# A change to a kernel

A Trainium2 kernel in raw Bass. Each change is traced through the code before it is run; then its result is given, and at the end why.

## The inputs

From the reference program:

~~~python
kernel_name = 'mk_gnn_ffn_d1_gnn_r32_45f451'
~~~

The reference program's inputs, by name, type and shape:

~~~text
x: float32 [3125, 256]
src: int32 [50000]
dst: int32 [50000]
edge_weight: float32 [50000]
L0_gnn_W1: float32 [256, 256]
L0_gnn_b1: float32 [256]
L0_gnn_W2: float32 [256, 256]
L0_gnn_b2: float32 [256]
L0_gnn_eps: float32 [1]
L0_gnn_offset: float32 [256]
L0_gnn_scale: float32 [256]
L0_ffn_Wr: float32 [256, 8]
L0_ffn_br: float32 [8]
L0_ffn_ln_g: float32 [8, 256]
L0_ffn_ln_b: float32 [8, 256]
L0_ffn_W1: float32 [8, 256, 1024]
L0_ffn_b1: float32 [8, 1024]
L0_ffn_W2: float32 [8, 1024, 256]
L0_ffn_b2: float32 [8, 256]
~~~

## The kernel

This version passes the check below. Parts that the changes do not touch are left out, as marked.

~~~python
from contextlib import ExitStack
import numpy as np
import concourse.bass as bass
from concourse import mybir
ALU = mybir.AluOpType
ACT = mybir.ActivationFunctionType
AX_X = mybir.AxisListType.X
F32 = mybir.dt.float32
F16 = mybir.dt.float16
BF16 = mybir.dt.bfloat16
I32 = mybir.dt.int32
U32 = mybir.dt.uint32
P = 128
def moe_gnn_program(nc, x, src, dst, edge_weight, gW1, gb1, gW2, gb2, geps, goffset, gscale,
                    Wr, br, ln_g, ln_b, W1, b1, W2, b2, sum_d):
    N, D = x.shape
    E = src.shape[0]
    NE, _, H = W1.shape
    KC, HC = D // P, H // P
    NT = (N + P - 1) // P
    LAST = N - (NT - 1) * P
    NB = NT
    EC = (E + P - 1) // P
    EFULL = E // P
    EREST = E - EFULL * P
    CH = (80, 104, 104, EC - 288)
    NCH = len(CH)
    HB = 8
    T0 = [sum(CH[:c]) for c in range(NCH)]
    SN = [-(-(C + NB - 1) // HB) * HB for C in CH]
    SB = [sum(SN[:c]) for c in range(NCH)]
    STEPS = sum(SN)
    CMAX = max(CH) + max(CH) % 2
    assert max(SN) <= P and all(t % HB == 0 for t in T0)
    RG = 20
    RING = 32
    LEAD = 2 * HB
    SWB = 3
    LAG = 5
    SR = 2 * HB
    PACK = 4
    KOFF = (NT // 2 + 1) * P
    BIG = float(1 << 20)
    SHIFT = 14
    LOW = 11
    XSCALE = 1024.0
    KTOP = 2
    LN_EPS, GNN_EPS = 1e-5, 1e-10
    RC = KTOP * NT
    FT = (N * KTOP + NE * (P - 1)) // P
    XR = 4
    FT += -FT % XR
    WSCALE = 32.0
    WE = 2 * KC * H
    assert WE == 2 * HC * D
    LATE = (4, 5, 6, 0, 1, 2, 7, 3)
    G = 5
    assert NT % G == 0
    xl_d = nc.dram_tensor("xl_d", (N, 2 * D), F16, kind="Internal").ap()
    xn_d = nc.dram_tensor("xn_d", (N + P, D), F32, kind="Internal").ap()
    biasrow_d = nc.dram_tensor("biasrow_d", (3, D), BF16, kind="Internal").ap()
    with ExitStack() as ctx:
        def sb(name, shape, dt):
            return ctx.enter_context(nc.sbuf_tensor(name, shape, dt))
        def sem(name):
            return ctx.enter_context(nc.semaphore(name))
        bank = [ctx.enter_context(nc.psum_tensor(f"bank{i}", [P, 512], F32)) for i in range(8)]
        Wall = sb("Wall", [P, 2 * NE * WE], F16)
        RA = sb("RA", [P, (NT + 1) * D], F32)
        RB = sb("RB", [P, NT * D], F32)
        gbuf = sb("gbuf", [P, 8, D], F32)
        stage = sb("stage", [P, KC * H], F32)
        W2BASE = NE * WE
        def f32view(t, at, n):
            return t[:, 2 * at:2 * (at + n)].bitcast(F32)
        def w2_part(e, a, part):
            pieces = Wall[:, W2BASE + e * WE + a * 2 * H:W2BASE + e * WE + (a + 1) * 2 * H]
            return pieces.rearrange("p (c two d) -> p c two d", two=2, d=D)[:, :, part, :]
        w2f = W2BASE // 2
        x_in = f32view(Wall, w2f, NT * D).rearrange("p (t d) -> p t d", d=D)
        x_parts = f32view(Wall, w2f + NT * D, NT * D).bitcast(F16).rearrange("p (t d) -> p t d", d=2 * D)
        ring = f32view(Wall, 2 * w2f - RING * D, RING * D).bitcast(F16)
        acc = RA[:, :].rearrange("p (t d) -> p t d", d=D)
        h2, xn = acc, acc
        x1 = RB[:, :].rearrange("p (t d) -> p t d", d=D)
        acc_odd = f32view(Wall, w2f, (NT + 1) * D)
        at = w2f + (NT + 1) * D
        gw1 = f32view(Wall, at, KC * D).rearrange("p (c n) -> p c n", c=KC)
        gw2 = f32view(Wall, at + KC * D, KC * D).rearrange("p (c n) -> p c n", c=KC)
        at += 2 * KC * D
        gb2_rows = f32view(Wall, at, D // 2).bitcast(BF16)[0:3, :]
        gsc_bc, gof_bc = gbuf[:, 6, :], gbuf[:, 7, :]
        assert at + D <= 2 * w2f - RING * D
        at = 0
# ... lines 95 to 114 left out
        PAY = 4
# ... lines 116 to 143 left out
        after = f32view(Wall, at, P).bitcast(F16)[0:NB, :]
# ... lines 145 to 169 left out
        SWF = SWB * HB * P
        TABF = STEPS + STEPS // PACK
        REPF = P
        XEARLY = (NT * D - SWF - TABF - REPF) // D
# ... lines 174 to 187 left out
        assert at <= NT * D
        stages = [stage[:, :], f32view(Wall, (NE - 1) * WE // 2, KC * H)]
        late_stages = [stage[:, :], f32view(Wall, w2f + (NE - 1) * WE // 2, KC * H)]
        def w2_staged(g, a):
            return late_stages[late_stage(g)][:, a * H:(a + 1) * H].rearrange("p (c d) -> p c d", d=D)
# ... lines 193 to 222 left out
        rstd = sb("rstd", [P, NT], F32)
        nmr = sb("nmr", [P, NT], F32)
# ... lines 225 to 239 left out
        def rslice(k, n):
            return rt[:, 200 * k:200 * k + n]
# ... lines 242 to 257 left out
        SCH = RC // 5
# ... lines 259 to 290 left out
        x_late = sem("x_late")
# ... lines 292 to 306 left out
        acc_sum = sem("acc_sum")
# ... lines 308 to 332 left out
        t_mm = sem("t_mm")
# ... lines 334 to 338 left out
        x_shift = sem("x_shift")
        centred = sem("centred")
        xn_coef = sem("xn_coef")
        norm_out = sem("norm_out")
# ... lines 343 to 371 left out
        FULL = (NT - 1) * P
        STORES = 16 * 2 * (NT // G + 1)
        def agg_out(n):
            return bank[1 + n // 2 % 3][:, n % 2 * D:(n % 2 + 1) * D]
        def groups(c):
            return (CH[c] + RG - 1) // RG
        def group_cols(c, k):
            return range(k * RG, min((k + 1) * RG, CH[c]))
        def sort_tick(c, k):
            return 1 + k * (CH[c] - 22) // CH[c + 1]
        def records_tick(c):
            return sort_tick(c, CH[c + 1] - 1) + 3
        def rank_ticks(c):
            n, whole = groups(c), CH[c - 2] if c > 1 else CH[0] - HB + 5
            gap = 3 if whole > 60 else 2
            m = gap * n
            names = ("total", "start", "base", "ends", "codes", "row", "spread", "place", "table", "take")
            ticks = (2, 4, 6, 9, 12, 15, 16, 18, 20, 23) if whole > 60 else (2, 3, 4, 5, 6, 7, 8, 9, 10, 11)
            at = dict(gap=gap, **{name: m + tick for name, tick in zip(names, ticks)})
            every = (whole - 6 - at["take"]) // n
            at.update(every=every, words=at["take"] + every * (n - 1) + 2)
            assert at["words"] <= whole - 3 and at["take"] - at["place"] <= 2 * every
            return at
        def part_of(i, first, every, n):
            k, off = divmod(i - first, every)
            return k if off == 0 and 0 <= k < n else None
        CONV = [(e, a) for e in range(NE) for a in range(2)]
        CONV_LOAD = {e: e + e // (NE - 1) for e in range(NE)}
        CONV_AT = {6 + 6 * j: j for j in range(len(CONV))}
        assert max(CONV_AT) < CH[-1]
        def late_stage(g):
            return g % 2 if g < NE - 2 else 0
        def late_staged(g):
            n = sum(late_stage(j) == late_stage(g) for j in range(g + 1))
            return n if late_stage(g) else n + sum(load % 2 == 0 for load in CONV_LOAD.values())
        late_tick = lambda j: 8 + 16 * j // 13
        LATE_AT = {late_tick(j): j for j in range(2 * (len(LATE) - 1))}
        def late_load_tick(g):
            last = [j for j in range(g) if late_stage(j) == late_stage(g)]
            return late_tick(2 * last[-1] + 1) + 1 if last else 0
        @block.sync
        def _(sp):
# ... lines 414 to 441 left out
            zrow = zero_h[:, :].bitcast(F32)
            for rows in (xn_d, sum_d):
                for h in range(KC):
                    sp.dma_start(rows[N:N + P, h * P:(h + 1) * P], zrow).then_inc(spare_zeroed, 16)
            sp.wait_ge(xl_stored, 16 * (NT // G + 1))
            sp.wait_ge(acc_set, NT // G)
            sp.dma_start(gw1, gW1.rearrange("(c p) n -> p c n", p=P)).then_inc(mlp_in, 16)
            sp.dma_start(gw2, gW2.rearrange("(c p) n -> p c n", p=P)).then_inc(mlp_in, 16)
            sp.dma_start(gsc_bc, gscale.partition_broadcast(P)).then_inc(mlp_in, 16)
            sp.dma_start(gof_bc, goffset.partition_broadcast(P)).then_inc(mlp_in, 16)
            sp.dma_start(x1[:, 0:XEARLY, :], x[0:XEARLY * P, :].rearrange("(t p) d -> p t d", p=P)).then_inc(x_early, 16)
            sp.wait_ge(gb2_ready, 1)
            sp.dma_start(biasrow_d.rearrange("k (p c) -> p k c", p=P), gb2parts[:, :, :]).then_inc(gb2_in, 16)
# ... lines 455 to 458 left out
            def load_w1(e, n):
                sp.dma_start(stages[n % 2].rearrange("p (c h) -> p c h", c=KC),
                             W1[e, :, :].rearrange("(c p) h -> p c h", p=P)).then_inc(staged[n % 2], 16)
            def load_w2(g):
                before = [j for j in range(g) if late_stage(j) == late_stage(g)]
                if late_stage(g) and not before:
                    sp.wait_ge(agg_added, STEPS)
                else:
                    sp.wait_ge(w_done, len(CONV) + (2 * (before[-1] + 1) if before else 0))
                sp.dma_start(late_stages[late_stage(g)].rearrange("p (c d) -> p c d", c=HC),
                             W2[LATE[g], :, :].rearrange("(c p) d -> p c d", p=P)).then_inc(staged_late[late_stage(g)], 16)
# ... lines 470 to 476 left out
            sp.wait_ge(x1_cleared, 1)
            sp.dma_start(x1[:, XEARLY:NT - 1, :], x[XEARLY * P:FULL, :].rearrange("(t p) d -> p t d", p=P)).then_inc(x_late, 16)
            sp.dma_start(x1[0:LAST, NT - 1, :], x[FULL:N, :]).then_inc(x_late, 16)
            def store_rows(g, rows, dst_d, ready):
                sp.wait_ge(ready, G * (g + 1))
                last = g == NT // G - 1
                full = G - 1 if last else G
                at = g * G * P
                sp.dma_start(dst_d[at:at + full * P, :].rearrange("(t p) d -> p t d", p=P),
                             rows[:, G * g:G * g + full, :]).then_inc(rows_stored, 16)
                if last:
                    sp.dma_start(dst_d[FULL:N, :], rows[0:LAST, NT - 1, :]).then_inc(rows_stored, 16)
            for n in range(NT + 3 * G):
                for g in range(1, len(LATE)):
                    if n == late_load_tick(g):
                        load_w2(g)
                if n >= 2 * G - 1 and (n + 1) % G == 0 and (n + 1) // G - 2 < NT // G:
                    store_rows((n + 1) // G - 2, x1, sum_d, x1_done)
                if n >= 2 * G + 2 and (n - 2) % G == 0 and (n - 2) // G - 2 < NT // G:
                    store_rows((n - 2) // G - 2, xn, xn_d, norm_out)
            sp.wait_ge(w_done, len(CONV) + 2 * len(LATE))
            sp.dma_start(b2_tab, b2.rearrange("e d -> (e d)").partition_broadcast(P)).then_inc(b2_in, 16)
# ... lines 499 to 501 left out
        def _(pool):
            steps = [0]
            def link(ins):
                steps[0] += 1
                ins.then_inc(pool_step, 1)
                pool.wait_ge(pool_step, steps[0])
# ... lines 508 to 548 left out
            link(pool.iota(iota_i[:, 0:2 * P], [[1, P], [0, 2]], base=P, channel_multiplier=0))
            link(pool.tensor_copy(rep, iota_i[:, 0:2 * P].rearrange("p (n c) -> p n c", c=2)))
            pool.memset(lane_h[:, EC:], 0.0)
            link(pool.memset(step_h[:, EC:], 0.0))
            pool.nop().then_inc(const_done, 1)
            link(pool.tensor_copy(own_rep, own_h.rearrange("p (b a) -> p b a", a=1).to_broadcast([N2, NB, RG])))
            link(pool.tensor_copy(blk_rep, iota_h[:, 0:NB].rearrange("p (b a) -> p b a", a=1).to_broadcast([P, NB, RG])))
            pool.nop().then_inc(const_done, 1)
            for n in range(NT + 1):
                if n < NT:
                    pool.wait_ge(hi_rows, n + 1)
                    pool.tensor_scalar(x_in[:, n, :], x_in[:, n, :], rstd[:, n:n + 1], nmr[:, n:n + 1], ALU.mult, ALU.add
                                       ).then_inc(xl_rows, 1)
                if n:
                    pool.wait_ge(xl_rows, n)
                    pool.tensor_tensor(x_parts[:, n - 1, D:2 * D], x_in[:, n - 1, :], x_parts[:, n - 1, 0:D], ALU.subtract
                                       ).then_inc(xl_done, 1)
            pool.memset(RA[:, :], 0.0).then_inc(acc_zeroed, 1)
            pool.wait_ge(xl_stored, 16 * (NT // G + 1))
            for c in range(NCH):
                pool.wait_ge(recs_taken, c + 1)
                for t in range(T0[c], T0[c] + CH[c]):
                    if t >= RING:
                        of = max(k for k in range(NCH) if T0[k] <= t - RING)
                        k = t - RING - T0[of]
                        pool.wait_ge(agg_mm, SB[of] + (SN[of] if k == CH[of] - 1 else k + NB))
                    pool.indirect_dma_start(
                        out=ring[:, t % RING * 2 * D:(t % RING + 1) * 2 * D], out_offset=None, in_=xl_d,
                        in_offset=bass.IndirectOffsetOnAxis(ap=rec_i[:, t:t + 1].bitcast(U32), axis=0),
                    ).then_inc(gathered[t % RING], 16)
            def shift(g):
                rows = x1[:, G * g:G * (g + 1), :]
                pool.tensor_tensor(rows, rows, gof_bc.rearrange("p (a d) -> p a d", a=1).to_broadcast([P, G, D]),
                                   ALU.add).then_inc(x_shift, 1)
            pool.wait_ge(mlp_in, 80)
            pool.wait_ge(x_early, 16)
            pool.wait_ge(agg_added, STEPS)
            for t in range(NT):
                pool.tensor_tensor(acc[:, t, :], acc[:, t, :], acc_odd[:, t * D:(t + 1) * D], ALU.add).then_inc(acc_sum, 1)
                if t >= 2 * G - 1 and (t + 1) % G == 0:
                    g = (t + 1) // G - 2
                    if g == XEARLY // G:
                        pool.wait_ge(x_late, 32)
                    shift(g)
            for g in range(NT // G - 1, NT // G):
                shift(g)
            for t in range(NT):
                pool.wait_ge(xn_coef, t // G + 1)
                pool.tensor_scalar(xn[:, t, :], x1[:, t, :], rstd[:, t:t + 1], nmr[:, t:t + 1],
                                   ALU.mult, ALU.add).then_inc(norm_out, 1)
            pool.wait_ge(pos_ready, 1)
            pool.wait_ge(rows_stored, STORES)
            for c in range(0, RC, 2):
                pool.tensor_scalar(slot_lo[:, c, :], iota_f[:, :], pos_lo[:, c:c + 1], None, ALU.is_equal
                                   ).then_inc(slot_lo_built, 1)
            pool.wait_ge(slots_ready, 1)
            pool.wait_ge(spare_zeroed, 64)
            def node_rows(t):
                return bass.IndirectOffsetOnAxis(ap=slot_tok[:, t:t + 1].bitcast(U32), axis=0)
            def gather(t):
                pool.indirect_dma_start(out=xs[t % XR], out_offset=None, in_=xn_d, in_offset=node_rows(t)
                                        ).then_inc(xs_in[t % XR], 16)
            for t in range(XR):
                gather(t)
            for t in range(FT):
                if t + XR < FT:
                    pool.wait_ge(ft_mm, 2 + t + 1)
                    gather(t + XR)
                pool.wait_ge(y_scaled, t + 1)
                if t:
                    pool.wait_ge(y_added[(t - 1) % 2], 16 * ((t - 1) // 2 + 1))
                    pool.sem_inc(y_free, 1)
                pool.indirect_dma_start(out=sum_d, out_offset=node_rows(t), in_=ysb[t % 2], in_offset=None,
                                        compute_op=ALU.add).then_inc(y_added[t % 2], 16)
        @block.tensor
        def _(pe):
            mm = nc.tensor.matmul
            pe.nop().then_inc(ft_mm, 2)
            pe.nop().then_inc(up_mm, 4)
            pe.nop().then_inc(down_mm, 2)
# ... lines 629 to 632 left out
            def column_counts(c, k):
                pe.wait_ge(oh_built, sum(groups(j) for j in range(c)) + k + 1)
                for t in group_cols(c, k):
                    m = mm(ranks[0:NB, t:t + 1], e_oh[c % 2][:, :, t], one_h[:, 0:1], start=True, stop=True)
                m.then_inc(col_counts, 1)
            def starts_of_blocks(c):
                pe.wait_ge(totals_ready, c + 1)
                mm(ranks[0:NB, 160:161], above[0:NB, 0:NB], incl[:, CH[c] - 1:CH[c]], start=True, stop=True).then_inc(block_starts, 1)
            def ends_of_pairs(c):
                pe.wait_ge(pairs_ready, c + 1)
                mm(ranks[0:NB, 164:165], upto[0:NB, 0:NB], pairs_n, start=True, stop=True).then_inc(pair_ends, 1)
            def row_of_codes(c):
                pe.wait_ge(codes_ready, c + 1)
                mm(ranks[0:1, 192:192 + SN[c]], down_h, sel[:, 0:SN[c]], start=True, stop=True)
                mm(ranks[0:1, 320:320 + SN[c]], delta_h, sel[:, 0:SN[c]], start=True, stop=True)
                mm(ranks[0:SN[c], 450:451], sel[:, 0:SN[c]], delta_h, start=True, stop=True).then_inc(code_row, 1)
            def places(c, k):
                n = sum(groups(j) for j in range(c)) + k
                cols = group_cols(c, k)
                w = len(cols) * NB
                pe.wait_ge(spread_built, n + 1)
                if n >= 2:
                    pe.wait_ge(place_taken, n - 1)
                o = bank[4 + n % 2][:, 0:w].rearrange("p (b t) -> p b t", b=NB)
                mm(o, above_big[:, :], e_oh[c % 2][:, :, cols[0]:cols[-1] + 1], start=True, stop=False)
                mm(o, unit_h, spread_d[n % 3][:, :, 0:len(cols)], start=False, stop=True).then_inc(place_mm, 1)
# ... lines 659 to 672 left out
            def sort_step(c, k):
                n, s = T0[c] + k, (T0[c] + k) % SR
                if n % HB == 0:
                    pe.wait_ge(lanes_built, n // HB + 1)
                pe.wait_ge(words_built, n + 1)
                if c and k == 0:
                    pe.wait_ge(idx_out, c)
                mm(bank[0][:, 0:PAY * SN[c]], lo_hot[:, n // HB % 2, n % HB // 2, :, n % 2],
                   hi_word[:, s, 0:2 * SN[c]].bitcast(F16), start=k == 0, stop=k == CH[c] - 1).then_inc(sort_mm, 1)
            def turn_indices(c):
                pe.wait_ge(idx_out, c + 1)
                nc.tensor.transpose(misc[0:SN[c], 0:P], idx_s[:, 0:SN[c]], ident[:, :]).then_inc(idx_turned, 1)
            def indices_by_tile(c):
                pe.wait_ge(idx_back, c + 1)
                mm(misc[:, P:P + CH[c]], idx_t[0:SN[c], :], tile_hot[c % 2][0:SN[c], 0:CH[c]], start=True, stop=True).then_inc(idx_mm, 1)
            words = {}
            def ring_slot(c, i):
                h, k = divmod(SB[c] + i, PACK)
                if k == 0:
                    if i == 0:
                        pe.wait_ge(steps_ready, c + 1)
                    words[h] = nc.s_assert_within(pe.value_load(slot_tab[0:1, h:h + 1]), min_val=0, max_val=RING ** PACK - 1,
                                                  skip_runtime_bounds_check_because="a word holds PACK slots of the ring")
                return (words[h] // RING ** k) % RING * (2 * D)
            def agg_step(c, i):
                n = SB[c] + i
                at = pe.snap(ring_slot(c, i))
                pe.wait_ge(sw_built, n + 1)
                if n % 2 == 0 and n >= 6:
                    pe.wait_ge(agg_added, n - 4)
                if i < CH[c]:
# ... lines 704 to 710 left out
            def ln_b_product(j):
                e, a = CONV[j]
                load = CONV_LOAD[e]
                pe.wait_ge(staged[load % 2], 16 * (load // 2 + 1))
                if j:
                    pe.wait_ge(w_done, j)
                for hc in range(HC // 2):
                    for kc in range(KC):
                        w = kc * H + (HC // 2 * a + hc) * P
                        m = mm(misc[:, hc:hc + 1], stages[load % 2][:, w:w + P],
                               biasT[:, 80 + KC * e + kc:81 + KC * e + kc], start=kc == 0, stop=kc == KC - 1)
                m.then_inc(b1_mm, 1)
# ... lines 723 to 744 left out
            for c in range(NCH):
                k = 0
                for i in range(SN[c]):
                    agg_step(c, i)
                    if c + 1 < NCH:
                        while k < CH[c + 1] and sort_tick(c, min(k + LAG, CH[c + 1] - 1)) < i:
                            sort_step(c + 1, k)
                            k += 1
# ... lines 753 to 762 left out
            for n in range(-2, NT + 2 * G + 3):
                t = n + 2
                if 0 <= t < NT:
                    if t >= 2:
                        pe.wait_ge(t_out, t - 1)
                    pe.wait_ge(acc_sum, t + 1)
                    for kc in range(KC):
                        m = nc.tensor.transpose(bank[t % 2][:, kc * P:kc * P + P], acc[:, t, kc * P:kc * P + P], ident[:, :])
                    m.then_inc(t_mm, 1)
                t = n - 2 * G - 2
                if 0 <= t < NT:
                    pe.wait_ge(norm_out, t + 1)
                    if t >= 2:
                        pe.wait_ge(r_out, t - 1)
# ... lines 777 to 823 left out
            def turn(t, q, n):
                pe.wait_ge(xs_in[q], 16 * n)
                pe.wait_ge(fx_split, t + 1)
                for kc in range(KC):
                    m = nc.tensor.transpose(bank[6 + q % 2][:, kc * P:kc * P + P], xs[q][:, kc * P:kc * P + P], ident[:, :])
                m.then_inc(ft_mm, 1)
            def experts(group):
                word = pe.value_load(exp_tab[0:1, bass.ds(group, 1)], min_val=0, max_val=NE ** (XR + 1) - 1)
                return [(word // NE ** k) % NE for k in range(XR + 1)]
            def up(t, q, ex):
                e = pe.snap(ex * WE)
                pe.wait_ge(fx_split, 2 + t + 1)
                for hb in range(2):
# ... lines 837 to 846 left out
            def down(t, q, ex):
                ew2 = pe.snap(ex * WE + W2BASE)
                pe.wait_ge(y_out, t + 1)
                pe.wait_ge(h_split, 2 + t + 1)
# ... lines 851 to 879 left out
        def _(act):
            act.nop().then_inc(gelu_done, 4)
            def root(nth, lo, hi):
                act.wait_ge(var_ready, nth)
                act.activation(rstd[:, lo:hi], lnt[:, 2, lo:hi], ACT.Sqrt).then_inc(root_done, 1)
            passed = lambda t: x_parts[:, t, 0:D].bitcast(BF16)
            for t in range(NT):
# ... lines 887 to 898 left out
            for t in range(NT):
                act.activation(x_parts[:, t, 0:D], x_in[:, t, :], ACT.Identity, scale=rstd[:, t:t + 1], bias=nmr[:, t:t + 1]
                               ).then_inc(hi_rows, 1)
            act.wait_ge(eps_in, 16)
# ... lines 903 to 906 left out
            def words(n):
                act.wait_ge(steps_built, n // HB + 1)
                S = SN[max(c for c in range(NCH) if T0[c] <= n)]
                for k in range(2):
                    last = act.activation(hi_word[:, n % SR, k * S:(k + 1) * S], hi_hot[:, n // HB % 2, n % HB // 2, 0:S, n % 2],
                                          ACT.Copy, scale=pay[k][:, n:n + 1])
                last.then_inc(words_built, 1)
            def sw_low(n):
                act.wait_ge(sw_hi, n // HB + 1)
                high, low = (Sw[:, n // HB % SWB, k, n % HB // 2, :, n % 2] for k in range(2))
                act.activation(low, high, ACT.Copy,
                               scale=rec_r[:, n:n + 1]).then_inc(sw_built, 1)
# ... lines 919 to 923 left out
            for n in range(LEAD):
                sw_low(n)
            for c in range(NCH - 1):
                k = 0
                for i in range(SN[c]):
                    while k < CH[c + 1] and sort_tick(c, k) <= i:
                        words(T0[c + 1] + k)
                        k += 1
                    if SB[c] + i + LEAD < STEPS:
                        sw_low(SB[c] + i + LEAD)
            def w1_high(e, a, load):
                act.wait_ge(staged[load % 2], 16 * (load // 2 + 1))
                if e == NE - 1:
                    assert load % 2 == 0
                    act.wait_ge(w_done, 2 * e)
                act.activation(Wall[:, e * WE + a * H:e * WE + (a + 1) * H], stages[load % 2][:, a * H:(a + 1) * H], ACT.Copy,
                               scale=biasT[:, 64 + KC * e + a:65 + KC * e + a]).then_inc(w_hi, 1)
            def w2_high(g, a):
                act.wait_ge(staged_late[late_stage(g)], 16 * late_staged(g))
                act.activation(w2_part(LATE[g], a, 0), w2_staged(g, a), ACT.Copy, scale=WSCALE).then_inc(w_hi, 1)
            act.wait_ge(g_scaled, 1)
            act.wait_ge(recs_taken, NCH)
            for i in range(SN[-1]):
                if SB[-1] + i + LEAD < STEPS:
                    sw_low(SB[-1] + i + LEAD)
                if i in CONV_AT:
                    e, a = CONV[CONV_AT[i]]
                    w1_high(e, a, CONV_LOAD[e])
            def late(j):
                e = LATE[j // 2]
                if e == 0 and j % 2 == 0:
                    act.wait_ge(acc_sum, NT)
                if e == NE - 1 and j % 2 == 0:
                    act.wait_ge(w_done, len(CONV) + j)
                w2_high(j // 2, j % 2)
            act.wait_ge(agg_added, STEPS)
            for n in range(-2, NT + 2 * G + 3):
                t = n + 2
                if 0 <= t < NT:
                    act.wait_ge(t_mm, t + 1)
                    if t >= 2:
                        act.wait_ge(h1_mm, t - 1)
                    act.activation(aggT[t % 2], bank[t % 2][:, 0:D], ACT.Copy, scale=w_back[:, 0:1]).then_inc(t_out, 1)
                t = n - 2 * G - 3
                if 0 <= t < NT:
                    act.wait_ge(r_mm, t + 1)
                    if t >= 2:
                        act.wait_ge(lg_mm, t - 1)
                    act.activation(xT[t % 2], bank[5 + t % 2][:, 0:D], ACT.Copy).then_inc(r_out, 1)
                t = n + 1
                if 0 <= t < NT:
                    act.wait_ge(h1_mm, t + 1)
                    if t >= 2:
                        act.wait_ge(h2_mm, t - 1)
                    for oc in range(KC):
                        act.activation(h1T[t % 2][:, oc * P:oc * P + P], bank[2 + t % 2][:, oc * P:oc * P + P], ACT.Relu,
                                       bias=biasT[:, 96 + oc:97 + oc]).then_inc(h1_out, 1)
                t = n
                if t > 0 and t % G == 0 and t <= NT + G:
                    g = t // G - 1
                    root(2 + g, G * max(g - 1, 0), min(G * (g + 1), NT))
                if 0 <= t < NT:
                    act.wait_ge(h2_mm, t + 1)
# ... lines 987 to 1004 left out
            def x_high(t, q):
                act.wait_ge(ft_mm, 2 + t + 1)
                act.wait_ge(up_mm, 2 * t + 2)
                act.activation(xhi[q], bank[6 + q][:, 0:D], ACT.Copy).then_inc(fx_hi, 1)
            def expert_word(group):
                return act.value_load(exp_tab[0:1, bass.ds(group, 1)], min_val=0, max_val=NE ** (XR + 1) - 1)
            def gelu(t, q, word, k):
                e = act.snap((word // NE ** k) % NE * HC)
                act.wait_ge(h_split, t + 1)
                for hb in range(2):
                    act.wait_ge(up_mm, 4 + 2 * t + hb + 1)
                    for hc in range(HC // 2 * hb, HC // 2 * (hb + 1)):
                        m = act.activation(h32[q][:, hc * P:hc * P + P], bank[2 * q + hb][:, (hc % 4) * P:(hc % 4) * P + P],
                                           ACT.Gelu, bias=b1T[:, bass.ds(e + hc, 1)], scale=1.0 / WSCALE)
                    m.then_inc(gelu_done, 1)
            def y_scale(t, q):
                act.wait_ge(y_out, 2 + t + 1)
                act.activation(ysb[q], ysb[q], ACT.Copy, scale=slot_gate[:, bass.ds(t, 1)]).then_inc(y_scaled, 1)
# ... lines 1023 to 1039 left out
        def _(dve):
            steps = [0]
            def link(ins):
                steps[0] += 1
                ins.then_inc(dve_step, 1)
                dve.wait_ge(dve_step, steps[0])
# ... lines 1046 to 1054 left out
            def column_hots(c, k):
                cols = group_cols(c, k)
                n, c0 = len(cols), T0[c] + k * RG
                number = blk_rep[:, :, 0:n] if c else iota_h[:, 0:NB].rearrange("p (b a) -> p b a", a=1).to_broadcast([P, NB, n])
                dve.tensor_tensor(e_oh[c % 2][:, :, cols[0]:cols[-1] + 1], number,
                                  blk_h[:, c0:c0 + n].rearrange("p (a t) -> p a t", a=1).to_broadcast([P, NB, n]),
                                  ALU.is_equal).then_inc(oh_built, 1)
            def totals(c):
                C = CH[c]
                dve.wait_ge(col_counts, sum(groups(j) for j in range(c + 1)))
                link(dve.tensor_tensor_scan(incl[:, 0:C], ones[0:NB, 0:C], ranks[0:NB, 0:C], 0.0, ALU.mult, ALU.add))
                dve.nop().then_inc(totals_ready, 1)
            def bases(c):
                C = CH[c]
# ... lines 1069 to 1082 left out
            def codes(c):
                C, S = CH[c], SN[c]
# ... lines 1085 to 1099 left out
            def step_table(c):
                C, S = CH[c], SN[c]
# ... lines 1102 to 1106 left out
                link(dve.tensor_tensor(tile_col[0:S, :], part_i[0:S, :], ranks[0:S, 450:451], ALU.subtract))
                link(dve.tensor_scalar(row_i[:, 0:S], row_t[:, 0:S], float(C - 1), float(T0[c]), ALU.min, ALU.add))
                link(dve.tensor_scalar(row_i[:, 0:S], row_i[:, 0:S], RING - 1, None, ALU.bitwise_and))
                link(dve.tensor_copy(row_t[:, 0:S], row_i[:, 0:S]))
# ... lines 1111 to 1118 left out
            def spread(c, k):
                cols = group_cols(c, k)
                n, w = sum(groups(j) for j in range(c)) + k, len(cols)
                if n >= 3:
                    dve.wait_ge(place_mm, n - 2)
                own = own_rep[:, :, 0:w] if c else own_h.rearrange("p (b a) -> p b a", a=1).to_broadcast([N2, NB, w])
                dve.tensor_tensor(spread_d[n % 3][:, :, 0:w], own,
                                  base_h[:, cols[0]:cols[-1] + 1].rearrange("p (a t) -> p a t", a=1).to_broadcast([N2, NB, w]),
                                  ALU.mult).then_inc(spread_built, 1)
            def take_places(c, k):
                cols = group_cols(c, k)
                n, w = sum(groups(j) for j in range(c)) + k, len(cols)
                dve.wait_ge(place_mm, n + 1)
                dve.tensor_reduce(pos_f[:, cols[0]:cols[-1] + 1], bank[4 + n % 2][:, 0:w * NB].rearrange("p (b t) -> p t b", b=NB),
                                  AX_X, ALU.max).then_inc(place_taken, 1)
            def lanes(c):
                C, c0 = CH[c], T0[c]
                dve.wait_ge(place_taken, sum(groups(j) for j in range(c + 1)))
                link(dve.tensor_scalar(pos_i[:, 0:C], pos_f[:, 0:C], -BIG, None, ALU.add))
                link(dve.tensor_scalar(pos_j[:, 0:C], pos_i[:, 0:C], P - 1, None, ALU.bitwise_and))
                link(dve.tensor_scalar(lane_h[:, c0:c0 + C], pos_j[:, 0:C], float(P), None, ALU.add))
                link(dve.tensor_scalar(pos_j[:, 0:C], pos_i[:, 0:C], 7, P - 1, ALU.arith_shift_right, ALU.bitwise_and))
                link(dve.tensor_scalar(pos_i[:, 0:C], pos_i[:, 0:C], SHIFT, None, ALU.arith_shift_right))
                link(dve.scalar_tensor_tensor(out=step_h[:, c0:c0 + C], in0=pos_j[:, 0:C], scalar=float(P), in1=pos_i[:, 0:C],
                                              op0=ALU.add, op1=ALU.add))
# ... lines 1144 to 1164 left out
            def moments(lo, hi):
                m0, v0, m1, v1 = (stats[:, lo:hi, k] for k in (1, 2, 4, 5))
                mean, dev, var = (lnt[:, k, lo:hi] for k in range(3))
                link(dve.tensor_tensor(mean, m0, m1, ALU.add))
                link(dve.tensor_tensor(dev, m0, m1, ALU.subtract))
                link(dve.tensor_tensor(var, v0, v1, ALU.add))
                link(dve.scalar_tensor_tensor(out=dev, in0=dev, scalar=0.25, in1=dev, op0=ALU.mult, op1=ALU.mult))
                link(dve.scalar_tensor_tensor(out=var, in0=var, scalar=1.0 / D, in1=dev, op0=ALU.mult, op1=ALU.add))
            def refine(r_, v_, tmp):
                link(dve.reciprocal(r_, r_))
                link(dve.tensor_tensor(tmp, r_, r_, ALU.mult))
                link(dve.scalar_tensor_tensor(out=tmp, in0=tmp, scalar=-0.5, in1=v_, op0=ALU.mult, op1=ALU.mult))
                link(dve.scalar_tensor_tensor(out=r_, in0=tmp, scalar=1.5, in1=r_, op0=ALU.add, op1=ALU.mult))
            def coefficients(nth, lo, hi):
                dve.wait_ge(root_done, nth)
                refine(rstd[:, lo:hi], lnt[:, 2, lo:hi], lnt[:, 1, lo:hi])
                link(dve.scalar_tensor_tensor(out=nmr[:, lo:hi], in0=lnt[:, 0, lo:hi], scalar=-0.5, in1=rstd[:, lo:hi],
                                              op0=ALU.mult, op1=ALU.mult))
            for k in range(groups(0)):
                column_hots(0, k)
            def node_and_index(at):
                link(dve.tensor_scalar(blk_i[:, at], e_key[:, at], P - 1, None, ALU.bitwise_and))
                dve.tensor_scalar(pay_h[0][:, at, 1], blk_i[:, at], float(P), None, ALU.add)
                link(dve.tensor_scalar(off_zero[:, at], e_idx[:, at], float(KOFF), float(P), ALU.is_ge, ALU.mult))
                dve.scalar_tensor_tensor(out=pay_h[1][:, at, 1], in0=e_idx[:, at], scalar=-float(KOFF), in1=off_zero[:, at],
                                         op0=ALU.add, op1=ALU.add)
            def weight_halves(at):
                link(dve.tensor_scalar(w_s[:, at], ew[:, at], w_scale[:, 0:1], None, ALU.mult))
                link(dve.tensor_copy(pay_h[0][:, at, 0], w_s[:, at]))
                link(dve.tensor_tensor(pay_h[1][:, at, 0], w_s[:, at], pay_h[0][:, at, 0], ALU.subtract))
# ... lines 1195 to 1220 left out
            def variances():
                dve.wait_ge(squares_done, 1)
                link(dve.tensor_scalar(lnt[:, 2, :], lnt[:, 1, :], 1.0 / D, LN_EPS, ALU.mult, ALU.add))
                dve.nop().then_inc(var_ready, 1)
            def scale_and_shift():
                dve.wait_ge(root_done, 1)
                refine(rstd[:, :], lnt[:, 2, :], lnt[:, 1, :])
                link(dve.tensor_scalar(rstd[:, :], rstd[:, :], XSCALE, None, ALU.mult))
                link(dve.tensor_tensor(nmr[:, :], lnt[:, 0, :], rstd[:, :], ALU.mult))
                dve.nop().then_inc(ln_ready, 1)
# ... lines 1231 to 1239 left out
            def sort_batch(j, w):
                n, s = j * HB, j % 2
                c = max(k for k in range(NCH) if T0[k] <= n)
                h = (w + 1) // 2
                number = lambda rows: rep[:, 0:rows, :].rearrange("p (a n) c -> p a n c", a=1).to_broadcast([P, h, rows, 2])
                along = lambda a, rows: (a[:, n:n + 2 * h].rearrange("p (h a c) -> p h a c", a=1, c=2)
                                         .to_broadcast([P, h, rows, 2]))
                if j >= 2:
                    dve.wait_ge(sort_mm, n - HB)
                dve.tensor_tensor(hi_hot[:, s, 0:h, 0:SN[c], :], number(SN[c]), along(step_h, SN[c]), ALU.is_equal
                                  ).then_inc(steps_built, 1)
                dve.tensor_tensor(lo_hot[:, s, 0:h, :, :], number(P), along(lane_h, P), ALU.is_equal).then_inc(lanes_built, 1)
# ... lines 1252 to 1267 left out
            def indices_back(c):
                dve.wait_ge(idx_turned, c + 1)
                dve.wait_ge(steps_ready, c + 1)
                link(dve.tensor_copy(idx_t[0:SN[c], :], bank[7][0:SN[c], 0:P]))
                dve.nop().then_inc(idx_back, 1)
            def indices(c):
                C, c0 = CH[c], T0[c]
                dve.wait_ge(idx_mm, c + 1)
                link(dve.tensor_scalar(step_f[:, 0:C], bank[7][:, P:P + C], 0.0, -float(P), ALU.is_gt, ALU.mult))
                link(dve.scalar_tensor_tensor(out=rec_i[:, c0:c0 + C], in0=bank[7][:, P:P + C], scalar=float(KOFF), in1=step_f[:, 0:C],
                                              op0=ALU.add, op1=ALU.add))
                dve.nop().then_inc(recs_taken, 1)
            dve.wait_ge(const_done, 5)
            sort_batch(0, HB)
            for n in range(CH[0]):
                if n % HB == 0 and n + HB < CH[0]:
                    sort_batch(n // HB + 1, HB)
                if n == 0:
# ... lines 1286 to 1298 left out
            for g in range(NT // G):
                rows = slice(G * g, G * (g + 1))
                dve.tensor_scalar(x_in[:, rows, :], x_in[:, rows, :], eps1[:, 0:1], None, ALU.mult).then_inc(acc_set, 1)
            def sw_batch(j):
                n, s = j * HB, j % SWB
                number = rep.rearrange("p (a n) c -> p a n c", a=1).to_broadcast([P, HB // 2, P, 2])
                along = lambda a: (a[:, n:n + HB].rearrange("p (h a c) -> p h a c", a=1, c=2)
                                   .to_broadcast([P, HB // 2, P, 2]))
                if j >= SWB:
                    dve.wait_ge(agg_mm, (j - SWB + 1) * HB)
                high = Sw[:, s, 0, :, :, :]
                link(dve.tensor_tensor(high, number, along(rec_key), ALU.is_equal))
                dve.tensor_tensor(high, high, along(rec_w), ALU.mult).then_inc(sw_hi, 1)
            def rows_of(n):
                return nc.s_assert_within(dve.value_load(blk_tab[0:1, n:n + 1]), min_val=0, max_val=NB * D,
                                          skip_runtime_bounds_check_because="a step's block is one of NB or the one after them")
            def agg_add(n, at):
                if n % 2 == 0:
                    dve.wait_ge(agg_mm, n + 2)
                if n >= 2:
                    dve.wait_ge(agg_added, n - 1)
                a = (acc_odd if n % 2 else RA)[:, bass.ds(at, D)]
                dve.tensor_tensor(a, a, agg_out(n), ALU.add).then_inc(agg_added, 1)
            def w1_low(j):
                e, a = CONV[j]
                dve.wait_ge(w_hi, j + 1)
                dve.scalar_tensor_tensor(out=Wall[:, e * WE + (KC + a) * H:e * WE + (KC + a + 1) * H],
                                         in0=stages[CONV_LOAD[e] % 2][:, a * H:(a + 1) * H], scalar=biasT[:, 64 + KC * e + a:65 + KC * e + a],
                                         in1=Wall[:, e * WE + a * H:e * WE + (a + 1) * H],
                                         op0=ALU.mult, op1=ALU.subtract)
                dve.wait_ge(b1_mm, 2 * e + a + 1)
                at = e * HC + a * (HC // 2)
                dve.tensor_tensor(b1T[:, at:at + HC // 2], biasT[:, at:at + HC // 2],
                                  bank[7][:, 0:HC // 2], ALU.add).then_inc(w_done, 1)
            def w2_low(g, a):
                e = LATE[g]
                dve.wait_ge(w_hi, len(CONV) + 2 * g + a + 1)
                dve.scalar_tensor_tensor(out=w2_part(e, a, 1), in0=w2_staged(g, a), scalar=WSCALE, in1=w2_part(e, a, 0),
                                         op0=ALU.mult, op1=ALU.subtract).then_inc(w_done, 1)
            def late(j):
                w2_low(j // 2, j % 2)
            dve.wait_ge(acc_zeroed, 1)
            dve.wait_ge(acc_set, NT // G)
            dve.wait_ge(xl_stored, 16 * (NT // G + 1))
            link(dve.memset(acc_odd[:, NT * D:], 0.0))
            for j in range(LEAD // HB):
                sw_batch(j)
            for c in range(NCH):
                k = 0
                for i in range(SN[c]):
                    if c + 2 < NCH:
                        rank_part(c + 2, i)
                    if c + 1 < NCH:
                        while k < CH[c + 1] and sort_tick(c, k) - 1 <= i:
                            sort_batch((T0[c + 1] + k) // HB, min(HB, CH[c + 1] - k))
                            k += HB
                        if i == records_tick(c):
# ... lines 1356 to 1360 left out
                    at = rows_of(SB[c] + i)
                    if (SB[c] + i) % HB == 0 and SB[c] + i + LEAD < STEPS:
                        sw_batch((SB[c] + i + LEAD) // HB)
                    agg_add(SB[c] + i, at)
                    if c + 1 == NCH and i in CONV_AT:
                        w1_low(CONV_AT[i])
                if c == 0:
                    dve.wait_ge(gb2_in, 16)
                    for part in range(3):
                        link(dve.tensor_copy(gb2parts[:, part, :], gb2raw[:, :]))
                        if part < 2:
                            link(dve.tensor_tensor(gb2raw[:, :], gb2raw[:, :], gb2parts[:, part, :], ALU.subtract))
                    dve.nop().then_inc(gb2_ready, 1)
                    dve.wait_ge(bias_mm, 2)
                    link(dve.tensor_scalar(biasT[:, 64:80], biasT[:, 64:80], WSCALE, None, ALU.mult))
                    dve.nop().then_inc(g_scaled, 1)
            dve.wait_ge(agg_mm, STEPS)
            link(dve.memset(x1[:, NT - 1, :], 0.0))
            dve.nop().then_inc(x1_cleared, 1)
            dve.wait_ge(mlp_in, 80)
            nstat = 0
            def row_stats(rows, t):
                dve.bn_stats(stats[:, t, :], rows[:, t, :]).then_inc(stats_done, 1)
            for n in range(NT + G + 1):
                u = n - G
                if n > 0 and n % G == 0:
                    g = n // G - 1
                    coefficients(2 + g, G * max(g - 1, 0), min(G * (g + 1), NT))
                    if g:
                        dve.nop().then_inc(xn_coef, 1)
                if 0 <= u < NT:
                    dve.scalar_tensor_tensor(out=h2[:, u, :], in0=h2[:, u, :], scalar=mean1[:, u:u + 1], in1=gsc_bc,
                                             op0=ALU.subtract, op1=ALU.mult).then_inc(centred, 1)
                if 0 <= u < NT:
                    dve.wait_ge(centred, u + 1)
                    dve.wait_ge(x_shift, u // G + 1)
                    dve.scalar_tensor_tensor(out=x1[:, u, :], in0=h2[:, u, :], scalar=rstd[:, u:u + 1], in1=x1[:, u, :],
                                             op0=ALU.mult, op1=ALU.add).then_inc(x1_done, 1)
                    dve.wait_ge(x1_done, u + 1)
                    row_stats(x1, u)
                    nstat += 1
                if n in LATE_AT:
                    late(LATE_AT[n])
                if n < NT:
                    dve.wait_ge(h2_relu, n + 1)
                    row_stats(h2, n)
                    nstat += 1
                if n % G == G - 1:
                    g = n // G
                    dve.wait_ge(stats_done, nstat)
                    moments(G * max(g - 1, 0), min(G * (g + 1), NT))
                    if g < NT // G:
                        w = slice(G * g, G * (g + 1))
                        link(dve.tensor_scalar(mean1[:, w], lnt[:, 0, w], 0.5, None, ALU.mult))
                        link(dve.tensor_scalar(lnt[:, 2, w], lnt[:, 2, w], GNN_EPS, None, ALU.add))
                    if g:
                        w = slice(G * (g - 1), G * g)
                        v_, u_ = lnt[:, 2, w], lnt[:, 3, w]
                        link(dve.tensor_scalar(u_, v_, LN_EPS, None, ALU.add))
                        link(dve.scalar_tensor_tensor(out=v_, in0=u_, scalar=LN_EPS, in1=v_, op0=ALU.mult, op1=ALU.add))
                        link(dve.reciprocal(u_, u_))
                        link(dve.tensor_tensor(u_, u_, v_, ALU.mult))
                    dve.nop().then_inc(var_ready, 1)
            dve.nop().then_inc(var_ready, 1)
            dve.wait_ge(root_done, 3 + NT // G)
            refine(lnt[:, 1, :], lnt[:, 3, :], lnt[:, 2, :])
            link(dve.tensor_tensor(lnt[:, 1, :], lnt[:, 1, :], lnt[:, 3, :], ALU.mult))
            def place(nth, B, T, oh, cum, work, S, pos, table, misc=bank[7]):
                flat = oh.rearrange("p b t -> p (b t)")
                cflat = cum.rearrange("p b t -> p (b t)")
                link(dve.tensor_tensor_scan(cflat, one_h[:, 0:1].to_broadcast([P, B * T]), flat, 0.0, ALU.mult, ALU.add))
                link(dve.tensor_copy(cprev[:, 1:B], cum[:, 0:B - 1, T - 1]))
                link(dve.memset(cprev[:, 0:1], 0.0))
# ... lines 1434 to 1457 left out
                dve.wait_ge(table_mm, nth)
                link(dve.tensor_scalar(table, misc[0:1, 128:128 + S], float(B - 1), None, ALU.min))
                return table
            dve.wait_ge(lg_mm, NT)
            bc_e = lambda a: a.rearrange("p (t a) -> p t a", a=1).to_broadcast([P, NT, NE])
            e_row = iota_f[:, 0:NE].rearrange("p (a e) -> p a e", a=1).to_broadcast([P, NT, NE])
            oh = r_oh.rearrange("p (b t) -> p b t", b=NE)
            link(dve.tensor_tensor(lg, bank[7][:, 0:NT * NE].rearrange("p (t e) -> p t e", e=NE), bc_e(lnt[:, 1, :]), ALU.mult))
            link(dve.tensor_tensor(lg, lg, br_bc[:, :].rearrange("p (a e) -> p a e", a=1).to_broadcast([P, NT, NE]), ALU.add))
            link(dve.tensor_scalar(r_ok, tile_at[:, 0:NT], part_i[:, 0:1], float(N), ALU.add, ALU.is_lt))
            for k in range(KTOP):
                link(dve.tensor_reduce(topv[:, k, :], lg, AX_X, ALU.max))
                link(dve.tensor_tensor(eq, lg, bc_e(topv[:, k, :]), ALU.is_lt))
                link(dve.scalar_tensor_tensor(out=cand, in0=eq, scalar=float(NE), in1=e_row, op0=ALU.mult, op1=ALU.add))
                link(dve.tensor_reduce(topi[:, k, :], cand, AX_X, ALU.min))
                link(dve.tensor_tensor(eq, e_row, bc_e(topi[:, k, :]), ALU.is_equal))
                if k == 0:
# ... lines 1475 to 1501 left out
            for c in range(RC // SCH):
                col = slice(c * SCH, (c + 1) * SCH)
                per = lambda a: a[:, col].rearrange("p (c a) -> p c a", a=1).to_broadcast([P, SCH, FT])
                link(dve.tensor_tensor(slot_hi[:, col, 1, :],
                                       iota_f[:, 0:FT].rearrange("p (a n) -> p a n", a=1).to_broadcast([P, SCH, FT]),
                                       per(pos_hi), ALU.is_equal))
                link(dve.tensor_tensor(slot_hi[:, col, 0, :], slot_hi[:, col, 1, :], per(node_no), ALU.mult))
# ... lines 1509 to 1519 left out
            def x_low(t, q):
                dve.wait_ge(fx_hi, t + 1)
                dve.wait_ge(up_mm, 2 * t + 2)
                dve.tensor_tensor(xlo[q], bank[6 + q][:, 0:D], xhi[q], ALU.subtract).then_inc(fx_split, 1)
            def h_parts(t, q):
                dve.wait_ge(gelu_done, 4 + 2 * t + 2)
                dve.wait_ge(down_mm, t + 1)
                dve.tensor_copy(hhi[q], h32[q]).then_inc(hhi_done, 1)
                dve.wait_ge(hhi_done, t + 1)
                dve.tensor_tensor(hlo[q], h32[q], hhi[q], ALU.subtract).then_inc(h_split, 1)
            def expert_word(group):
                return dve.value_load(exp_tab[0:1, bass.ds(group, 1)], min_val=0, max_val=NE ** (XR + 1) - 1)
            def y_rows(t, q, word, k):
                b = dve.snap((word // NE ** k) % NE * D)
                dve.wait_ge(down_mm, 2 + t + 1)
                dve.wait_ge(y_free, t + 1)
                dve.scalar_tensor_tensor(out=ysb[q], in0=b2_tab[:, bass.ds(b, D)], scalar=WSCALE, in1=bank[4 + q][:, D:2 * D],
                                         op0=ALU.mult, op1=ALU.add).then_inc(y_half, 1)
                dve.wait_ge(y_half, t + 1)
                dve.tensor_tensor(ysb[q], ysb[q], bank[4 + q][:, 0:D], ALU.add).then_inc(y_out, 1)
# ... lines 1540 to 1557 left out
_OUT = ((3125, 256), "float32")
_SPARE = 128
def kernel(**inputs):
# ... lines 1561 to 1565 left out
    for name, a in inputs.items():
        a = np.ascontiguousarray(a)
        arrays[f"in_{name}"] = a
        args.append(nc.dram_tensor(f"in_{name}", a.shape, mybir.dt.from_np(a.dtype), kind="ExternalInput").ap())
    out = nc.dram_tensor("out_dram", (_OUT[0][0] + _SPARE, _OUT[0][1]), F32, kind="ExternalOutput").ap()
# ... lines 1571 to 1574 left out
~~~

## The check

Each version is built for the chip and then run in the instruction-level simulator with its race detector on. The run must end, and the outputs must be finite and agree with the reference within bounds. A version can fail by a data race, a semaphore race, a deadlock, NaN or inf, wrong values, a read of memory that it has not written, or a refusal by the build. The simulator fills memory that was never written with NaN and refuses most reads of bytes that still belong to an earlier tile. The race detector takes semaphore waits and drains, with what follows from them, as order. Queue order serves between TensorE's matmuls and transposes, except in the row-tile case below; on another engine it does not order a compute instruction's write after an earlier compute instruction's read, whatever the distance. It also counts as data races, when nothing orders them, two engines on one PSUM bank and 32-partition quadrant, reads included; two matmuls from different row tiles of one tiling mode into one bank and quadrant; and two Pool instructions in which different Q7 cores both read or both write the same 16 partitions, the cores being counted from each operand's start partition. A wait on an engine's compute instruction covers its earlier compute instructions. Most reads of SBUF or PSUM bytes last written under another tensor's name are refused, padding included.

## Change 1, to the kernel above

~~~diff
--- before.py
+++ after.py
@@ -56,6 +56,7 @@
     LATE = (4, 5, 6, 0, 1, 2, 7, 3)
     G = 5
     assert NT % G == 0
+    AHEAD = 4
     xl_d = nc.dram_tensor("xl_d", (N, 2 * D), F16, kind="Internal").ap()
     xn_d = nc.dram_tensor("xn_d", (N + P, D), F32, kind="Internal").ap()
     biasrow_d = nc.dram_tensor("biasrow_d", (3, D), BF16, kind="Internal").ap()
@@ -576,26 +577,25 @@
                         out=ring[:, t % RING * 2 * D:(t % RING + 1) * 2 * D], out_offset=None, in_=xl_d,
                         in_offset=bass.IndirectOffsetOnAxis(ap=rec_i[:, t:t + 1].bitcast(U32), axis=0),
                     ).then_inc(gathered[t % RING], 16)
-            def shift(g):
-                rows = x1[:, G * g:G * (g + 1), :]
-                pool.tensor_tensor(rows, rows, gof_bc.rearrange("p (a d) -> p a d", a=1).to_broadcast([P, G, D]),
-                                   ALU.add).then_inc(x_shift, 1)
             pool.wait_ge(mlp_in, 80)
             pool.wait_ge(x_early, 16)
             pool.wait_ge(agg_added, STEPS)
-            for t in range(NT):
-                pool.tensor_tensor(acc[:, t, :], acc[:, t, :], acc_odd[:, t * D:(t + 1) * D], ALU.add).then_inc(acc_sum, 1)
-                if t >= 2 * G - 1 and (t + 1) % G == 0:
-                    g = (t + 1) // G - 2
-                    if g == XEARLY // G:
-                        pool.wait_ge(x_late, 32)
-                    shift(g)
-            for g in range(NT // G - 1, NT // G):
-                shift(g)
-            for t in range(NT):
-                pool.wait_ge(xn_coef, t // G + 1)
-                pool.tensor_scalar(xn[:, t, :], x1[:, t, :], rstd[:, t:t + 1], nmr[:, t:t + 1],
-                                   ALU.mult, ALU.add).then_inc(norm_out, 1)
+            for t in range(NT + 4 * G):
+                u = t - AHEAD
+                if 0 <= u < NT:
+                    pool.wait_ge(t_mm, u + 1)
+                if t < NT:
+                    pool.tensor_tensor(acc[:, t, :], acc[:, t, :], acc_odd[:, t * D:(t + 1) * D], ALU.add).then_inc(acc_sum, 1)
+                if u == XEARLY:
+                    pool.wait_ge(x_late, 32)
+                if 0 <= u < NT:
+                    pool.tensor_tensor(x1[:, u, :], x1[:, u, :], gof_bc, ALU.add).then_inc(x_shift, 1)
+                g = (t - 3 * G + 2) // G - 1
+                if (t - 3 * G + 2) % G == 0 and 0 <= g < NT // G:
+                    pool.wait_ge(xn_coef, g + 1)
+                    for v in range(G * g, G * (g + 1)):
+                        pool.tensor_scalar(xn[:, v, :], x1[:, v, :], rstd[:, v:v + 1], nmr[:, v:v + 1],
+                                           ALU.mult, ALU.add).then_inc(norm_out, 1)
             pool.wait_ge(pos_ready, 1)
             pool.wait_ge(rows_stored, STORES)
             for c in range(0, RC, 2):
@@ -951,8 +951,8 @@
                     w1_high(e, a, CONV_LOAD[e])
             def late(j):
                 e = LATE[j // 2]
-                if e == 0 and j % 2 == 0:
-                    act.wait_ge(acc_sum, NT)
+                if e < NE // 2 - 1 and j % 2 == 0:
+                    act.wait_ge(acc_sum, (e + 1) * WE // (2 * D))
                 if e == NE - 1 and j % 2 == 0:
                     act.wait_ge(w_done, len(CONV) + j)
                 w2_high(j // 2, j % 2)
@@ -1393,7 +1393,7 @@
                                              op0=ALU.subtract, op1=ALU.mult).then_inc(centred, 1)
                 if 0 <= u < NT:
                     dve.wait_ge(centred, u + 1)
-                    dve.wait_ge(x_shift, u // G + 1)
+                    dve.wait_ge(x_shift, u + 1)
                     dve.scalar_tensor_tensor(out=x1[:, u, :], in0=h2[:, u, :], scalar=rstd[:, u:u + 1], in1=x1[:, u, :],
                                              op0=ALU.mult, op1=ALU.add).then_inc(x1_done, 1)
                     dve.wait_ge(x1_done, u + 1)
~~~

### Trace

1. The diff, hunk by hunk.
- Constants: a new `AHEAD = 4`.
- Pool: the three loops (sums into `acc`, grouped `shift(g)`, normalised rows into `xn`) become one loop over `range(NT + 4 * G)`. It touches RA (`acc`/`xn`), RB (`x1`), `acc_odd`, `gof_bc`, `rstd` and `nmr`, with semaphores `t_mm` (a new wait), `acc_sum`, `x_late`, `x_shift` (now one per tile), `xn_coef` and `norm_out`.
- Act `late`: the wait `acc_sum >= NT` at e == 0 becomes `(e + 1) * WE // (2 * D)` for e < NE // 2 - 1.
- DVE: `x_shift >= u // G + 1` becomes `u + 1`.

2. Sizes. `_OUT` gives N = 3125 and D = 256, so NT = 25, G = 5 and KC = 2. `gelu` fills banks as hc % 4 over HC // 2 per bank, which suggests HC = 8, and `assert WE == 2 * HC * D` then gives WE = 4096. Eight experts are listed in LATE, so NE = 8. The act thresholds are 8, 16 and 24 for e = 0, 1, 2, all integers.

3. Does each threshold cover what the W2 conversion overwrites? `acc_odd` starts at fp32 word `w2f`, the start of W2. Expert e takes 2048 words, which is tiles 8e to 8e+7. Expert 0 covers tiles 0..7, and `acc_sum >= 8` follows the sum of tile 7. Expert 1 covers 8..15 with 16; expert 2 covers 16..23 with 24. A Pool wait covers earlier Pool instructions, so the reads of `acc_odd` are finished. DVE's `w2_low` writes part 1 of the same piece only after `w_hi`, so it inherits the order.

4. Expert 3 covers tile 24, the spare row, `gw1`, `gw2` and `gb2_rows`, and has lost the transitive wait on 25. It is LATE[7], j = 14 and 15. `LATE_AT` is built from `range(2 * (len(LATE) - 1))`, j = 0..13, so these two are outside the table. The act call site is left out. By its tick n = 22 act waits `t_mm >= 25`, and PE issued that transpose after `acc_sum >= 25`; at n = 24 act waits `h2_mm >= 25`, after the use of `gw2`. The load for g = 7 is at sp's tick 25, behind `norm_out >= 15`, which Pool issues at t = 28, after the sum of tile 24. The order behind the sum of tile 24 stands even by that path alone. Experts 4..7 lie at word 24576 and above, past `acc_odd`.

5. The Pool loop by hand, t 0..44.
- t = 0..3: sums only. t = 4: u = 0, wait `t_mm >= 1`, sum 4, shift tile 0.
- t = 14: u = 10. XEARLY depends on E; `u == XEARLY` precedes the first tile that the late DMA fills whatever the value, even one that is no multiple of G. Sp issues both late DMAs before its store loop, after `x1_cleared`, which DVE raises before its own tile loop. No printed link leads back to this Pool loop.
- t = 18: (18 - 13) % 5 == 0, g = 0. t = 23, 28, 33, 38 give g = 1, 2, 3, 4. All are below 45. The last shift, u = 24, is at t = 28. Totals: `acc_sum` 25, `x_shift` 25, `norm_out` 25.

6. Can Pool's `xn_coef` wait close a cycle? It raises value g + 1 at DVE's n = 5g + 10.
- g = 0, t = 18: Pool first waits `t_mm >= 15`. PE makes it at n = 12 (tile 14), and within that iteration the transpose precedes `norm_out >= 1`. It needs `acc_sum` 15, given at t = 14. So PE is not stuck before the transpose. Before this wait Pool has issued 19 sums and 15 shifts. DVE up to n = 9 needs `x_shift` 5 and `h2_relu` 10. Root 3 is in act's n = 10, needing `t_mm` 13.
- g = 1, t = 23: `t_mm >= 20` comes in PE's n = 17, before `norm_out >= 6`; n = 16 needed only `norm_out` 5, already given.
- General g: `t_mm >= 5g + 15` is in PE's n = 5g + 12. Its previous iteration asks for `norm_out >= 5g`, exactly what group g - 1 supplied. It is tight, but met.

7. DVE and act for general g. Act's n = 5g + 10 holds root g + 3. Its `r_mm` wait is 5g - 2, available. For g = 0, 1 and 2 its `h1_mm` wait is for tile 5g + 11; the PE code for that is left out, but the natural place is n = 5g + 10, past `norm_out >= 5g - 1`, available. DVE's n = 5g + 9 needs `x_shift` 5g + 5 against 5g + 15 issued. For g = 4, all shifts are complete.

8. Does the new act wait block anything? `late_tick` gives j = 6 at 15, j = 8 at 17, j = 10 at 20. At 20 act wants `acc_sum` 24, which Pool issues at t = 23 before that trip's `xn_coef` wait. Besides the `x_late` wait of step 5, to get to t = 23 Pool needs only `xn_coef` 1 (DVE n = 10) and `t_mm` 20 (PE n = 17), both reachable with act below 20. No cycle.

9. Sync's order: n = 12 stores xn group 0 (`norm_out` 5); n = 14 stores x1 group 1; n = 15 loads g = 4, used from act's tick 17. `norm_out` 5 needs DVE n = 10 and PE n = 12. n = 17 loads g = 5 before its store. n = 20 loads g = 6 after `norm_out` 10 and `x1_done` 15 (DVE n = 19), used at tick 22. `norm_out` 10 needs DVE n = 15 and PE n = 17. All lie below the consumer's tick.

10. Coefficient lifetime. Pool now reads `rstd`/`nmr` for tiles 0..4 while DVE goes on. Could they be overwritten? At n = 10 `coefficients` covers 0:10, writing the final values of 0:5; at n = 15 it covers 5:15, and act's `root` uses the same ranges. So after `xn_coef` g + 1, columns 5g..5g+4 are not rewritten in this loop. The last, n = 30, covers 20:25 and gives value 5.

11. Does `xn[:, v, :]`, which is `acc[:, v, :]`, overwrite anything still needed? PE's read of tile v precedes act's t_out and relu; DVE's last read of `h2` tile v is at n = v + 5, before the linked coefficient instructions and the `xn_coef` nop. The first Pool read of `acc[v]` is ordered through `acc_sum`, PE and that chain, not by Pool's queue. `x1[v]` is only read by then by DVE stats, the store and Pool.

12. Per-tile shift: DVE waits `x_shift >= u + 1`, so it reads `x1[u]` after its own shift. `mlp_in >= 80` and `x_early` remain before the loop for `gof_bc` and early tiles. The new operands are plain SBUF [128, 256] fp32 slices; the Trainium skill's GPSIMD page bars only PSUM, and none is used. Every operand starts at partition 0, so each core keeps its own 16 partitions.

13. Weighing. The riskiest new access is act's conversion of experts 0..2 over `acc_odd` before all sums are done; `(e + 1) * WE // (2 * D)` closes it tile for tile. The tightest progress point is `t_mm >= 5g + 15` before group g's `norm_out`, closed because PE transposes before its `norm_out` wait. What remains uncertain is the unprinted middle of PE's and act's tile loops. The forecast is that this version passes.

Verdict before the run: it passes the check (chance of passing: 90 in 100).

### Result

The version passed the check. It also gave the right result on a Trainium2 chip.

## Why change 1 passed

A near version deadlocked:

~~~text
DeadlockException: Deadlock detected!
simulate(): machine quiescent with 24 timeline(s) still parked — deadlock:
  core 0 I-132: parked on SemWait { wait: SyncWait { sync_type: semaphore, id: 219, ant_name: Some("norm_out"), wait_mode: sem_ge_imm, wait_value: Some(5), wait_reg: None }, receive_overhead_ns: 0 }
  core 0 I-15469: parked on SemWait { wait: SyncWait { sync_type: semaphore, id: 219, ant_name: Some("norm_out"), wait_mode: sem_ge_imm, wait_value: Some(1), wait_reg: None }, receive_overhead_ns: 29 }
[cut]
~~~

From that version to this one:

~~~diff
--- before.py
+++ after.py
@@ -581,18 +581,20 @@
             pool.wait_ge(x_early, 16)
             pool.wait_ge(agg_added, STEPS)
-            for t in range(NT + AHEAD):
+            for t in range(NT + 4 * G):
                 u = t - AHEAD
-                if u >= 0:
-                    pool.wait_ge(t_mm, min(u + 1, NT))
+                if 0 <= u < NT:
+                    pool.wait_ge(t_mm, u + 1)
                 if t < NT:
                     pool.tensor_tensor(acc[:, t, :], acc[:, t, :], acc_odd[:, t * D:(t + 1) * D], ALU.add).then_inc(acc_sum, 1)
                 if u == XEARLY:
                     pool.wait_ge(x_late, 32)
-                if u >= 0:
+                if 0 <= u < NT:
                     pool.tensor_tensor(x1[:, u, :], x1[:, u, :], gof_bc, ALU.add).then_inc(x_shift, 1)
-            for t in range(NT):
-                pool.wait_ge(xn_coef, t // G + 1)
-                pool.tensor_scalar(xn[:, t, :], x1[:, t, :], rstd[:, t:t + 1], nmr[:, t:t + 1],
-                                   ALU.mult, ALU.add).then_inc(norm_out, 1)
+                g = (t - 3 * G + 2) // G - 1
+                if (t - 3 * G + 2) % G == 0 and 0 <= g < NT // G:
+                    pool.wait_ge(xn_coef, g + 1)
+                    for v in range(G * g, G * (g + 1)):
+                        pool.tensor_scalar(xn[:, v, :], x1[:, v, :], rstd[:, v:v + 1], nmr[:, v:v + 1],
+                                           ALU.mult, ALU.add).then_inc(norm_out, 1)
             pool.wait_ge(pos_ready, 1)
             pool.wait_ge(rows_stored, STORES)
~~~

The most fragile point is Pool's first `norm_out` against PE's tile loop. At n = 12 PE transposes tile 14 (`t_mm` 15), then runs `pe.wait_ge(norm_out, t + 1)` with value 1, before it can transpose tile 15.

In the near version, every sum and shift came before `xn`, so Pool had to meet `pool.wait_ge(t_mm, min(u + 1, NT))` up to 25 first. At t = 19 it wants `t_mm` 16 while PE waits for `norm_out` 1, which is a cycle. The message fits: the wait for 1 is likely PE's (I-15469), and the wait for 5 is likely the first `store_rows(..., norm_out)` on sync (I-132). Pool's own line is cut.

The passing version emits group 0 at t = 18, through `(t - 3 * G + 2) % G == 0`. Pool has by then asked only for `t_mm` 15. Groups 1 and 2 come at t = 23 and 28 with `t_mm` 20 and 25, while PE has needed only `norm_out` 5 and 10 to get there.

The rule, from code and message, is that a queue cannot pass an unmet wait. The change's other risk, W2 written over `acc_odd`, is held for experts 0, 1 and 2 by `act.wait_ge(acc_sum, (e + 1) * WE // (2 * D))`: 8, 16 and 24. Expert 3, which covers tile 24, is ordered by the path in step 4.

The trace in hindsight. Step 6 decided it: `t_mm` 15 precedes `norm_out` 1 in PE's n = 12, so Pool's group 0 can be reached. Step 3 closed the overlay for experts 0 to 2 tile for tile, and step 4 closed it for expert 3.

One wording is false. Step 6 says "General g: `t_mm >= 5g + 15` is in PE's n = 5g + 12", step 7 counts "5g + 15 issued" shifts, and step 13 repeats the bound; it holds only for g = 0, 1, 2. The last such wait is 25, at t = 28, so groups 3 and 4 have no further `t_mm` wait and 25 shifts at most. Progress is unaffected.

Step 2 inferred the HC and NE sizes. Step 7's `h1_mm` placement and step 4's act call site rested on left-out lines. The pass settles the doubt about that unprinted middle.

To carry over. When a producer's loop on an in-order queue gains waits on its consumer's progress, find the largest count the consumer reaches before it needs the producer's later output, and check that this output is issued before any larger count is awaited.
